# A change to a kernel

A Trainium2 kernel in raw Bass. Each change is traced through the code before it is run; then its result is given, and at the end why.

## The inputs

From the reference program:

~~~python
kernel_name = 'mk_seq_postln_d1_jaxref_r4_a902ff'
_drawn_inputs = setup_inputs
def setup_inputs(seed: int=0):
    np.random.seed(seed)
    _w = jnp.asarray
    def _L0_attn_setup():
        import jax, jax.numpy as jnp
        import numpy as np
        DIM = 256
        N_HEADS = 16
        HEAD_DIM = DIM // N_HEADS
        SCALE = HEAD_DIM ** (-0.5)
        key = jax.random.key(seed)
        k1, k2, k3 = jax.random.split(key, 3)
        x = jax.random.normal(k1, (4, 512, DIM), dtype=jnp.float32)
        w_qkv = jax.random.normal(k2, (DIM, 3 * DIM), dtype=jnp.float32) * DIM ** (-0.5)
        w_proj = jax.random.normal(k3, (DIM, DIM), dtype=jnp.float32) * DIM ** (-0.5)
        b_proj = jnp.zeros((DIM,), dtype=jnp.float32)
        return {'x': x, 'w_qkv': w_qkv, 'w_proj': w_proj, 'b_proj': b_proj}
    _L0_attn_in = _L0_attn_setup()
    def _L0_ffn_setup():
        import jax, jax.numpy as jnp
        import numpy as np
        B, C, D = (2, 512, 256)
        I = 512
        E, K = (8, 2)
        CF = 1.25
        key = jax.random.key(seed)
        k1, k2, k3, k4 = jax.random.split(key, 4)
        scale = 0.02
        return {'hidden_states': jax.random.normal(k1, (B, C, D), jnp.float32), 'Wg': jax.random.normal(k2, (E, D), jnp.float32) * scale, 'W1': jax.random.normal(k3, (E, D, 2 * I), jnp.float32) * scale, 'W2': jax.random.normal(k4, (E, I, D), jnp.float32) * scale}
    _L0_ffn_in = _L0_ffn_setup()
    _d = {'L0_attn_x': _L0_attn_in['x'], 'L0_attn_w_qkv': _L0_attn_in['w_qkv'], 'L0_attn_w_proj': _L0_attn_in['w_proj'], 'L0_attn_b_proj': _L0_attn_in['b_proj'], 'L0_ffn_Wg': _L0_ffn_in['Wg'], 'L0_ffn_W1': _L0_ffn_in['W1'], 'L0_ffn_W2': _L0_ffn_in['W2']}
    _x0 = _d['L0_attn_x']
    _d['L0_attn_x'] = jax.random.normal(jax.random.fold_in(jax.random.key(seed), 1), (32, 512, 256), dtype=_x0.dtype)
    del _x0
    return _d
def setup_inputs(seed=0):
    import zlib
    import numpy as np
    out = dict(_drawn_inputs(seed))
    spreads = {'L0_attn_b_proj': (0.0, 0.1)}
    factors = {'L0_ffn_Wg': 3.652, 'L0_ffn_W1': 3.188, 'L0_ffn_W2': 3.181}
    for name, (base, spread) in spreads.items():
        noise = np.random.default_rng([zlib.crc32(name.encode()), seed]).standard_normal(out[name].shape)
        drawn = base * np.exp(spread * noise) if base else spread * noise
        out[name] = jnp.asarray(drawn.astype(out[name].dtype))
    for name, factor in factors.items():
        out[name] = (out[name] * factor).astype(out[name].dtype)
    return out
~~~

## The kernel

This version passes the check below. Parts that the changes do not touch are left out, as marked.

~~~python
from contextlib import ExitStack
import concourse.bass as bass
from concourse import mybir
P = 128
TILES = 4
SEQ = P * TILES
DIM = 256
KT = DIM // P
HEADS = 16
HD = DIM // HEADS
GROUPS = 4
HG = HEADS // GROUPS
GP = HG * HD
TERMS = 3
STACK = TERMS * HD
AUG = 2
HALF = P // 2
PAIRS = HG // 2
UNITS = HG * TILES
ALL = GROUPS * UNITS
RING = 8
ROWS = 3
EXPERTS = 8
# ... lines 24 to 26 left out
SCALE = HD ** -0.5
EPS = 1e-5
ROW = DIM + 4
C_ID, C_DIFF, C_G1, C_E0 = DIM, DIM + 1, DIM + 2, DIM + 3
COL = 32
FAR = 1 << 20
F32 = mybir.dt.float32
F32R = mybir.dt.float32r
BF16 = mybir.dt.bfloat16
U32 = mybir.dt.uint32
ALU = mybir.AluOpType
ACT = mybir.ActivationFunctionType
# ... lines 39 to 58 stand in the diff
for c_, order_ in enumerate(ORDER):
    for step_ in order_:
        if isinstance(step_, int):
            STEPS.append(("pair", c_ // TILES, HG * (c_ % TILES) + step_))
        else:
            STEPS.append(("values" if step_ == "pv" else "round", c_, step_))
NAMES = [step_[2] for step_ in STEPS if step_[0] == "round"]
OFFSETS = {"xT": 1, "qk": 1, "v": 1, "turn": -1, "oT": -1, "proj": -1, "peak": 0,
# ... lines 67 to 73 stand in the diff
PIECES = [piece_ for n_ in NAMES for piece_ in pieces_of(n_)]
BY_DVE = [piece_ for piece_ in PIECES if piece_[0].rstrip("0123") in BY_DVE_KINDS]
BY_ACT = [piece_ for piece_ in PIECES if piece_ not in BY_DVE]
BANKS = 7
TURNS = []
for kind_, where_, which_ in STEPS:
    if kind_ == "pair":
        TURNS += [("rows", where_ * UNITS + which_), ("cols", where_ * UNITS + which_)]
    elif kind_ == "round":
        TURNS += [("round", piece_) for piece_ in pieces_of(which_)]
PLACE = {turn: i for i, turn in enumerate(TURNS)}
# ... lines 85 to 93 left out
def wait_emptied(engine, s_free, by_and_value):
    by, value = by_and_value
    wait(engine, s_free[by], value)
class Iteration:
    def __init__(self, pair, odd, n_seq, filling=False):
# ... lines 99 to 101 left out
        self.odd = odd % 2
        self.known = isinstance(pair, int)
        self.n_seq = n_seq
    def on(self, offset):
        return not self.known or 0 <= self.b + offset < self.n_seq
    def counted(self, last, shift, items, offset):
        total = 0
        for c in range(-1, self.b + shift + 1):
            for item in items:
                total += 0 <= c + offset(item) < self.n_seq
                if c == self.b + shift and item == last:
# ... lines 113 to 116 left out
    def emptied(self, name, shift=0, piece=-1):
        last = pieces_of(name)[piece]
        by = int(last in BY_DVE)
        return by, self.counted(last, shift, BY_DVE if by else BY_ACT, lambda piece: OFFSET[piece[0]])
    def pairs(self, offset):
        return (self.pair + (self.odd + offset) // 2) * 16 + 16
    def bank(self, turn):
        return (self.b * len(TURNS) + PLACE[turn]) % BANKS
    def before(self, turn):
        i, ago = PLACE[turn] - BANKS, 0
        while True:
            if i < 0:
                i, ago = i + len(TURNS), ago + 1
            kind, which = TURNS[i]
            if self.b - ago < -1:
                return "none", 0, 0
            off = 0 if kind == "rows" else OFFSET[which[0]] if kind == "round" else cols_of(which // UNITS)[1]
# ... lines 134 to 162 left out
def attention(nc, x, w_qkv, w_proj, b_proj, w_gate, x1_dram, table, stacks, probs, weights):
    n_seq = x.shape[0]
    cap = table.shape[0] // EXPERTS
    per = cap // SEQ
    assert cap % SEQ == 0 and per % 2 == 0 and per <= n_seq - 2
# ... lines 168 to 170 left out
    with ExitStack() as ctx:
        def sb(name, shape, dt=F32):
            return ctx.enter_context(nc.sbuf_tensor(name, shape, dt))
# ... lines 174 to 177 left out
        ps = [psum(f"ps{i}", [P, SEQ]) for i in range(BANKS)]
        ps_pv = psum("ps_pv", [P, SEQ])
        ident = sb("ident", [P, P])
        before = sb("before", [P, P], BF16)
# ... lines 182 to 184 left out
        w_in = sb("w_in", [P, KT, 3 * DIM])
        w_qk_hi = sb("w_qk_hi", [P, KT, 4, P], F32R)
        w_qk_lo = sb("w_qk_lo", [P, KT, 4, P], F32R)
        w_v_hi = sb("w_v_hi", [P, KT, DIM], F32R)
        w_v_lo = sb("w_v_lo", [P, KT, DIM], F32R)
        w_out = sb("w_out", [P, KT, DIM])
        bias = sb("bias", [P, DIM])
        gate_rows = sb("gate_rows", [EXPERTS, DIM])
        gate_t = sb("gate_t", [P, KT, COL])
        blank = sb("blank", [P, TILES, ROW])
        xs = [sb(f"xs{i}", [P, TILES, DIM]) for i in range(2)]
        xb = [sb(f"xb{i}", [P, TILES, DIM]) for i in range(2)]
        x_t = sb("x_t", [P, KT, SEQ])
        x_t_hi = sb("x_t_hi", [P, KT, SEQ], F32R)
        x_t_lo = sb("x_t_lo", [P, KT, SEQ], F32R)
        qk = [sb(f"qk{i}", [P, 2, SEQ]) for i in range(2)]
        v_part = sb("v_part", [P, SEQ])
        qk_hi = [sb(f"qk_hi{i}", [P, 4, SEQ], F32R) for i in range(2)]
        qk_lo = [sb(f"qk_lo{i}", [P, 4, SEQ], F32R) for i in range(2)]
        v = [sb(f"v{i}", [P, TILES, HEADS, HD + 1]) for i in range(2)]
        q_stack, k_stack = stacks[:GROUPS], stacks[GROUPS:]
        peak = [sb(f"peak{i}", [P, UNITS]) for i in range(2)]
# ... lines 207 to 214 stand in the diff
        stats = sb("stats", [P, TILES, 6])
        mv = sb("mv", [P, TILES, 2])
        var_eps = sb("var_eps", [P, TILES])
        rstd = sb("rstd", [P, TILES])
        row = [sb(f"row{i}", [P, TILES, ROW]) for i in range(2)]
        x1_t = sb("x1_t", [P, KT, SEQ])
        logit_t = sb("logit_t", [P, SEQ // 2])
        logit = sb("logit", [P, TILES, EXPERTS])
# ... lines 223 to 258 left out
        s_exp = sem("s_exp")
# ... lines 260 to 262 left out
        s_free = [sem("s_free_act"), sem("s_free_dve")]
        s_xhi, s_xlo = sem("s_xhi"), sem("s_xlo")
        s_hi, s_lo = sem("s_hi"), sem("s_lo")
        s_qk, s_v = sem("s_qk"), sem("s_v")
        s_rsum, s_o = sem("s_rsum"), sem("s_o")
# ... lines 268 to 283 left out
        def _(sp):
            sp.dma_start(xs[0][:].rearrange("p t c -> p (t c)"), x_rows[0]).then_inc(s_x[0], 16)
            sp.dma_start(w_in[:], w_qkv.rearrange("(k p) n -> p k n", p=P)).then_inc(s_weights, 16)
            sp.dma_start(w_out[:], w_proj.rearrange("(k p) n -> p k n", p=P)).then_inc(s_weights, 16)
            sp.dma_start(gate_rows[:], w_gate).then_inc(s_weights, 16)
            sp.dma_start(bias[:], b_proj.rearrange("(a n) -> a n", a=1).to_broadcast([P, DIM])).then_inc(s_weights, 16)
            sp.dma_start(xs[1][:].rearrange("p t c -> p (t c)"), x_rows[1]).then_inc(s_x[1], 16)
            def body(it):
                b = it.b
                for s in range(4):
                    g, off = (s + 1) % 4, 0 if s < 3 else 1
                    if it.on(off):
                        wait(sp, s_cols, (b + (off - 1)) * 64 + (UNITS * (g + 1)))
# ... lines 297 to 303 left out
                        for half_ in range(2):
                            part = slice(first + half_ * (GP // 2), first + (half_ + 1) * (GP // 2))
                            for r, (a, c) in enumerate([(hi, hi), (lo, hi), (hi, lo)]):
                                rows = slice(HALF * half_ + HD * r, HALF * half_ + HD * (r + 1))
                                sp.dma_start(q_stack[g][rows].bitcast(F32), a[part, m, :].bitcast(F32)).then_inc(s_stack[g], 16)
                                sp.dma_start(k_stack[g][rows].bitcast(F32), c[part, 2 + m, :].bitcast(F32)).then_inc(s_stack[g], 16)
                    g, off = (s - 1) % 4, 0 if s > 0 else -1
                    if it.on(off):
                        wait_emptied(sp, s_free, it.emptied(f"peak{g}"))
                        for half_ in range(2):
                            rows = slice(HALF * half_ + STACK, HALF * half_ + STACK + AUG)
                            sp.dma_start(q_stack[g][rows].bitcast(F32),
                                         peak_rows[g % 2][half_ * UNITS:(half_ + 1) * UNITS]).then_inc(s_aug[g], 16)
                    if s == 0 and it.on(-2):
                        wait(sp, s_x1, (b - 1) * TILES)
                        settle(sp, s_waited_sp)
                        sp.dma_start(x1_rows[b - 2], row[it.odd][:, :, 0:DIM]).then_inc(s_y, 16)
                    if s == 3 and it.on(2) and not (it.known and b < 0):
                        wait(sp, s_xb, b + 1)
                        settle(sp, s_waited_sp)
                        if it.on(0):
                            sp.wait_ge(s_full, it.full("xT", -1))
                            settle(sp, s_waited_sp)
                        sp.dma_start(xs[it.odd][:].rearrange("p t c -> p (t c)"), x_rows[b + 2]).then_inc(s_x[it.odd], 16)
                    if s == 3 and it.known and b == n_seq:
                        sp.wait_ge(s_pv, n_seq * UNITS)
# ... lines 330 to 340 left out
        def _(pool):
            pool.memset(ident[:], 0.0).then_inc(s_const, 1)
# ... lines 343 to 351 left out
            pool.affine_select(out=ident[:], in_=ident[:], compare_op=ALU.not_equal, fill=1.0, base=0,
# ... lines 353 to 357 left out
            for g in range(GROUPS):
                for half_ in range(2):
                    rows = slice(HALF * half_ + 32, HALF * half_ + HALF)
                    if g + half_ == 0:
                        pool.wait_ge(s_blank, 2)
                    else:
                        pool.wait_ge(s_pad, 2 * g + half_)
                    pool.memset(k_stack[g][rows].bitcast(F32), 1.0).then_inc(s_pad, 1)
            pool.wait_ge(s_pad, 2 * GROUPS)
# ... lines 367 to 372 stand in the diff
                        pool.tensor_copy(x_t_hi[:, n, :], x_t[:, n, :]).then_inc(s_xhi, 1)
                        pool.wait_ge(s_xhi, (b + 1) * KT + (n + 1))
                        pool.tensor_tensor(x_t_lo[:, n, :], x_t[:, n, :], x_t_hi[:, n, :].bitcast(F32),
                                           ALU.subtract).then_inc(s_xlo, 1)
                    par = (it.odd + 1) % 2
                    for n in range(4):
                        wait_emptied(pool, s_free, it.emptied(f"qk{n}"))
                        pool.tensor_tensor(qk[n % 2][:, 0], qk[n % 2][:, 0], qk[n % 2][:, 1], ALU.add).then_inc(s_qk, 1)
                        pool.wait_ge(s_qk, (b + 1) * 4 + (n + 1))
                        pool.tensor_copy(qk_hi[par][:, n, :], qk[n % 2][:, 0]).then_inc(s_hi, 1)
# ... lines 383 to 388 stand in the diff
                    settle(pool, s_waited_pool)
                    for k in range(TOPK):
                        for t in range(TILES):
                            c = k * TILES + t
                            pool.indirect_dma_start(
                                table, bass.IndirectOffsetOnAxis(ap=slot[:, c:c + 1], axis=0), row[it.odd][:, t, :], None,
                                bounds_check=table.shape[0] - 1, oob_is_err=False).then_inc(s_scatter, 16)
                if it.on(-1):
                    pool.wait_ge(s_bn, 8 * b)
                    settle(pool, s_waited_pool)
                    pool.tensor_scalar(var_eps[:], mv[:, :, 1], EPS, None, ALU.add).then_inc(s_pool, 1)
                    pool.wait_ge(s_pool, 2 * b - 1)
                    pool.tensor_tensor(rstd[:], var_eps[:], half[:], ALU.pow).then_inc(s_pool, 1)
                    pool.wait_ge(s_pool, 2 * b)
                    wait(pool, s_scatter, (b - 2) * (16 * TOPK * TILES))
                    wait(pool, s_y, (b - 2) * 16)
                    settle(pool, s_waited_pool)
                    for t in range(0 if it.known and b == n_seq else TILES):
# ... lines 407 to 417 stand in the diff
                        wait_emptied(pool, s_free, it.emptied("proj1"))
                    pool.tensor_tensor(xb[(it.odd + 1) % 2][:], xs[1 - it.odd][:],
                                       bias[:].rearrange("p (a c) -> p a c", a=1).to_broadcast([P, TILES, DIM]),
                                       ALU.add).then_inc(s_xb, 1)
            iterations(pool, n_seq, body, per)
            pool.wait_ge(s_scatter, 16 * TOPK * TILES * n_seq)
        @block.tensor
        def _(pe):
            pe.wait_ge(s_weights, 64)
            pe.wait_ge(s_const, 8)
            for k in range(KT):
                last = pe.transpose(ps[0][:, k * EXPERTS:(k + 1) * EXPERTS], gate_rows[:, k * P:(k + 1) * P],
                                    ident[0:EXPERTS, 0:EXPERTS])
            last.then_inc(s_gate, 1)
# ... lines 432 to 434 left out
            def wait_bank(it, turn):
                kind, which, ago = it.before(turn)
                if kind == "rows":
                    wait(pe, s_max, (it.b - ago) * ALL + (which + 1))
                elif kind == "cols":
                    g, off = cols_of(which // UNITS)
                    wait(pe, s_exp, (it.b + (off - ago)) * ALL + (UNITS * g + which % UNITS + 1))
                elif kind == "round":
                    wait_emptied(pe, s_free, it.emptied(which[0], -ago, which[1]))
            def round_(it, name):
                b = it.b
                banks = [ps[it.bank(("round", piece))] for piece in pieces_of(name)]
                ps_m = banks[0]
                for piece in pieces_of(name):
                    wait_bank(it, ("round", piece))
                kind, n = name.rstrip("0123"), int(name[-1]) if name[-1].isdigit() else 0
                def result_of(earlier, shift=0):
                    wait_emptied(pe, s_free, it.emptied(earlier, shift))
                def turn_halves(tiles):
                    for i, tile in enumerate(tiles):
                        for a, bank in enumerate(banks):
                            part = slice(a * HALF, (a + 1) * HALF)
                            last = pe.transpose(bank[0:tile.shape[1], i * HALF:(i + 1) * HALF], tile[part],
                                                ident[part, part])
                    return last
                if kind == "peak":
                    pe.wait_ge(s_parts, (b + OFFSET[name]) * GROUPS + (n + 1))
                    last = pe.transpose(ps_m[0:2 * UNITS, 0:P], peak_parts[n % 2][:].bitcast(F32), ident[:])
                elif kind == "xT":
                    pe.wait_ge(s_x[1 - it.odd], it.pairs(1))
                    last = turn_halves([xs[1 - it.odd][:, t, k * P:(k + 1) * P] for k in range(KT) for t in range(TILES)])
                elif kind == "qk":
                    if n == 0:
                        pe.wait_ge(s_xlo, (b + 1) * KT + KT)
                    for k in range(KT):
                        for p, (w, tok) in enumerate([(w_qk_hi, x_t_hi), (w_qk_hi, x_t_lo), (w_qk_lo, x_t_hi)]):
                            for a, bank in enumerate(banks):
                                part = slice(a * HALF, (a + 1) * HALF)
# ... lines 473 to 478 stand in the diff
                            for p, (xt, w) in enumerate([(x_t_hi, w_v_hi), (x_t_hi, w_v_lo), (x_t_lo, w_v_hi)]):
                                for a, bank in enumerate(banks):
                                    part = slice(a * HALF, (a + 1) * HALF)
                                    last = pe.matmul(bank[:, t * DIM:(t + 1) * DIM], xt[part, k, tok], w[part, k, :],
# ... lines 483 to 489 stand in the diff
                elif kind == "proj":
                    if n == 0:
                        result_of("oT")
# ... lines 493 to 502 stand in the diff
                elif kind == "logit":
                    result_of("x1T")
                    for h in range(2):
                        for k in range(KT):
                            c = COL * (KT * h + k)
                            last = pe.matmul(ps_m[c:c + COL, 0:2 * P].rearrange("p (c q) -> p c q", c=2), gate_t[:, k, :],
                                             x1_t[:, k, :].rearrange("p (c h q) -> p h c q", c=2, h=2)[:, h],
                                             start=True, stop=True)
                elif kind == "logitT":
                    result_of("logit")
                    for c in range(2):
                        last = pe.transpose(ps_m[:, c * P:(c + 1) * P], logit_t[:, c * P:(c + 1) * P], ident[:])
                else:
                    pe.wait_ge(s_route, (b - 2) * ROUTE + COUNTED)
                    pe.matmul(ps_m[:, 0:EXPERTS], before[:], row_count[:], start=True, stop=False)
                    last = pe.matmul(ps_m[:, 0:EXPERTS], ones[:], carry[:], start=False, stop=True)
                last.then_inc(s_full, 1)
            def body(it):
                b = it.b
                def pair(s, j):
                    n = s * UNITS + j
                    if it.on(0):
# ... lines 525 to 528 left out
                        part = slice(HALF * half_, HALF * half_ + STACK)
                        pe.matmul(ps[it.bank(("rows", n))][:], q_stack[s][part, h, t * P:(t + 1) * P],
                                  k_stack[s][part, h, :], start=True, stop=True).then_inc(s_rows, 1)
                    g, off = cols_of(s)
                    if it.on(off):
# ... lines 534 to 536 left out
                        t, h, half_ = j // HG, j % HG // 2, j % 2
                        part = slice(HALF * half_, HALF * half_ + STACK + AUG)
                        pe.matmul(ps[it.bank(("cols", n))][:], k_stack[g][part, h, t * P:(t + 1) * P],
                                  q_stack[g][part, h, :], start=True, stop=True).then_inc(s_cols, 1)
                def values(c):
# ... lines 542 to 544 left out
                    if it.on(off):
                        if t == 0:
                            wait(pe, s_pvout, (b + off) * GROUPS + g)
                            if g == 0:
                                pe.wait_ge(s_v, (b + off) * 2 + 2)
                        pe.wait_ge(s_exp, (b + off) * 64 + (16 * g + HG * (t + 1)))
                        par = (it.odd + off) % 2
                        for h in range(HG):
                            last = pe.matmul(ps_pv[32 * h:32 * h + HD + 1, :], v[par][:, t, HG * g + h, :],
                                             probs[:, (HG * t + h) % RING, :], start=t == 0, stop=t == TILES - 1)
                        last.then_inc(s_pv, 1)
                for kind, where, which in STEPS:
                    if kind == "pair":
                        pair(where, which)
                    elif kind == "values":
                        values(where)
                    elif it.on(OFFSET[which]):
                        round_(it, which)
            iterations(pe, n_seq, body)
        @block.scalar
        def _(act):
            def body(it):
                b = it.b
                def copy_out(out, in_):
                    act.copy(out, in_).then_inc(s_free[0], 1)
                def by_half(x_t, a):
                    return x_t[:].rearrange("p k (t a q) -> p a (k t) q", a=2, q=HALF)[:, a]
                def empty(name):
                    banks = [ps[it.bank(("round", piece))] for piece in pieces_of(name)]
# ... lines 574 to 580 left out
                    elif kind == "xT":
                        wait(act, s_xlo, b * KT + KT)
                    elif kind == "v":
                        wait(act, s_v, (b + 1) * 2 + n)
                    elif kind == "qk":
                        wait(act, s_lo, (b + 1) * 4 + (n - 1))
                    elif kind == "turn":
                        wait(act, s_o, (b + OFFSET[name]) * GROUPS + n)
                    act.wait_ge(s_full, it.full(name))
                    if kind == "peak":
                        copy_out(peak_rows[n % 2][:], banks[0][0:2 * UNITS, 0:P])
                    elif kind == "qk":
                        for a in range(2):
                            copy_out(qk[n % 2][:, a], banks[a][:])
                    elif kind == "v":
                        copy_out(v[(it.odd + 1) % 2][:, 2 * n:2 * n + 2, :, 0:HD],
                                 banks[0][:].rearrange("p (t h d) -> p t h d", t=2, h=HEADS))
# ... lines 598 to 610 stand in the diff
                        if j % HG == 0:
                            wait(act, s_pv, (b + off) * 16 + (4 * g + j // HG - 1))
                        act.wait_ge(s_cols, (b + off) * 64 + (16 * g + j + 1))
                        act.activation(probs[:, j % RING, :], ps[it.bank(("cols", s * UNITS + j))][:], ACT.Exp,
                                       scale=SCALE).then_inc(s_exp, 1)
                def values_out(s):
                    g, off = cols_of(s - 1) if s else (1, -1)
                    if it.on(off):
                        act.wait_ge(s_pv, (b + off) * 16 + (4 * g + 4))
                        before_ = {0: ("turn0", -1), 1: ("turn1", 0), 2: ("turn2", 0), 3: ("turn3", 0)}[s]
                        if (b + off) * 4 + g > 0:
                            act.wait_ge(s_full, it.full(*before_))
                        act.copy(pv[:], ps_pv[:]).then_inc(s_pvout, 1)
                for kind, where, which in STEPS:
                    if kind == "pair":
                        exponential(where, which)
                        if where == 2 and which == 4 and it.on(-2):
                            act.wait_ge(s_route, (b - 2) * ROUTE + LED)
                            act.activation(e_lead[:], lead[:], ACT.Exp).then_inc(s_lead, 1)
                    elif kind == "round":
                        if pieces_of(which)[0] in BY_ACT and it.on(OFFSET[which]):
                            empty(which)
                    elif where % TILES == 0:
                        values_out(where // TILES)
# ... lines 635 to 640 left out
        def _(dve):
            dve.memset(gate_t[:], 0.0).then_inc(s_zero, 1)
            dve.wait_ge(s_weights, 64)
            def split_weights(part):
                for m in range(4):
                    for g in range(2):
                        for k in range(KT):
                            raw = w_in[:, k, m * P + g * GP:m * P + (g + 1) * GP].rearrange("p (h a r) -> p a r h",
                                                                                            h=PAIRS, a=2)
                            cols = slice(g * GP, (g + 1) * GP)
                            part(*[w[:, k, m, cols].rearrange("p (a r h) -> p a r h", a=2, h=PAIRS)
                                   for w in (w_qk_hi, w_qk_lo)], raw)
                return part(w_v_hi[:], w_v_lo[:], w_in[:, :, 2 * DIM:])
# ... lines 654 to 659 left out
            dve.tensor_copy(gate_t[:, :, 0:EXPERTS],
                            ps[0][:, 0:KT * EXPERTS].rearrange("p (k e) -> p k e", k=KT)).then_inc(s_gate, 1)
            for i in range(2):
                dve.memset(v[i][:, :, :, HD:HD + 1], 1.0)
            dve.memset(ps_pv[:], 0.0)
            dve.memset(carry[:], 0.0)
            dve.memset(count[:, 0, :], 0.0).then_inc(s_zero, 1)
            def body(it):
                b = it.b
                def full(name):
                    dve.wait_ge(s_full, it.full(name))
# ... lines 671 to 687 stand in the diff
                    bank = it.bank(("round", (f"proj{n}", 0)))
# ... lines 689 to 700 stand in the diff
                        dve.bn_stats(stats[:, t, :], y[:, t, :]).then_inc(s_bn, 1)
                def aggregates(n):
                    dve.wait_ge(s_bn, (b - 1) * 8 + (4 * n + 2))
                    settle(dve, s_waited_dve)
                    for t in (2 * n, 2 * n + 1):
                        dve.bn_aggr(mv[:, t, :], stats[:, t, :]).then_inc(s_bn, 1)
# ... lines 707 to 712 left out
                def route_top():
                    full("logitT")
                    bank = it.bank(("round", ("logitT", 0)))
                    halves = ps[bank][:, 0:2 * P].rearrange("p (t k e) -> p t e k", t=TILES, k=KT)
                    dve.tensor_reduce(logit[:], halves[:, :, 0:EXPERTS, :], AX.X, ALU.add).then_inc(s_free[1], 1)
                    wait_emptied(dve, s_free, it.emptied("logitT"))
                    settle(dve, s_waited_dve)
                    for t in range(TILES):
                        link(dve.max(top[:, t, :], logit[:, t, :]))
                def route_experts():
                    linked()
                    settle(dve, s_waited_dve)
                    for t in range(TILES):
                        link(dve.max_index(top_i[:, t, :], top[:, t, :], logit[:, t, :]))
                def route_chosen():
                    linked()
                    link(dve.tensor_copy(chosen[:], top_i[:, :, 0:TOPK].rearrange("p t k -> p k t")))
                def route_hot():
                    linked()
                    link(dve.tensor_tensor(
                        hot[:], number[:].rearrange("p (a e) -> p a e", a=1).to_broadcast([P, TOPK * TILES, EXPERTS]),
                        chosen[:].rearrange("p k (t a) -> p (k t) a", a=1).to_broadcast([P, TOPK * TILES, EXPERTS]),
                        ALU.is_equal))
                def route_both():
                    linked()
                    link(dve.tensor_tensor(both[:], hot[:, 0:TILES, :], hot[:, TILES:, :], ALU.add))
                def route_count(t):
                    linked()
                    link(dve.tensor_tensor(count[:, t, :], count[:, t - 1, :], both[:, t - 1, :], ALU.add))
                def route_total():
                    linked()
                    link(dve.tensor_tensor(row_count[:], count[:, TILES - 1, :], both[:, TILES - 1, :], ALU.add))
                    link(dve.tensor_tensor(lead[:], top[:, :, 1], top[:, :, 0], ALU.subtract))
                def route_place():
                    full("place")
                    bank = it.bank(("round", ("place", 0)))
                    base = ps[bank][:, 0:EXPERTS].rearrange("p (a e) -> p a e", a=1).to_broadcast([P, TILES, EXPERTS])
                    dve.tensor_tensor(pos_all[:], count[:], base, ALU.add).then_inc(s_free[1], 1)
                    link(dve.tensor_tensor(carry[:], carry[:], row_count[:], ALU.add))
                def route_own():
                    wait_emptied(dve, s_free, it.emptied("place"))
                    for k in range(TOPK):
                        link(dve.tensor_tensor(hot_pos[:, k * TILES:(k + 1) * TILES, :],
                                               hot[:, k * TILES:(k + 1) * TILES, :], pos_all[:], ALU.mult))
                def route_pos():
                    linked()
                    link(dve.tensor_reduce(pos[:], hot_pos[:], AX.X, ALU.add))
                def route_slots():
                    linked()
                    link(dve.tensor_scalar(over[:], pos[:], float(cap), float(FAR), ALU.is_ge, ALU.mult))
                    link(dve.scalar_tensor_tensor(slot_f[:], chosen[:].rearrange("p k t -> p (k t)"), float(cap),
                                                  pos[:], ALU.mult, ALU.add))
                def route_sum():
# ... lines 766 to 768 left out
                    link(dve.tensor_tensor(slot[:], slot_f[:], over[:], ALU.add))
                def route_gates(n):
                    if n == 0:
                        dve.wait_ge(s_lead, b - 1)
                        link(dve.tensor_scalar(e_sum[:], e_lead[:], 1.0, None, ALU.add))
                        return
                    linked()
                    if n == 1:
                        link(dve.reciprocal(g0[:], e_sum[:]))
                    elif n == 2:
                        link(dve.tensor_tensor(row[it.odd][:, :, C_G1], e_lead[:], g0[:], ALU.mult))
                    else:
                        link(dve.tensor_tensor(row[it.odd][:, :, C_DIFF], g0[:], row[it.odd][:, :, C_G1], ALU.subtract))
                        dve.tensor_copy(row[it.odd][:, :, C_E0], chosen[:, 0, :])
# ... lines 783 to 796 stand in the diff
                        dve.wait_ge(s_rows, b * ALL + (n + 1))
                        if j == 0:
                            wait(dve, s_parts, b * GROUPS + (s - 1))
                        half_, h, t = rows_unit(j)
                        u = (half_ * PAIRS + h) * TILES + t
                        dve.tensor_reduce(peak[s % 2][:, u:u + 1], ps[it.bank(("rows", n))][:], AX.X, ALU.max,
                                          negate=True).then_inc(s_max, 1)
                def peaks(s, part):
                    g, off = (s - 1) % 4, 0 if s > 0 else -1
                    if it.on(off):
                        parts = peak_parts[g % 2][:].rearrange("p (a r u) -> p a r u", a=2, r=AUG)
                        heads = peak[g % 2][:].rearrange("p (a u) -> p a u", a=2)
                        if part == 0:
                            if (b + off, g) >= (0, 2):
                                dve.wait_ge(s_full, it.full(f"peak{(g - 2) % 4}", -1 if g in (0, 3) else 0))
                            dve.wait_ge(s_max, b * ALL + s * UNITS)
# ... lines 813 to 815 left out
                            dve.tensor_tensor(parts[:, :, 1], heads, parts[:, :, 0].bitcast(F32),
                                              ALU.subtract).then_inc(s_parts, 1)
                for kind, where, which in STEPS:
                    if kind == "pair":
                        if (where, which) in route and it.on(-2):
                            route[where, which][0](*route[where, which][1:])
# ... lines 822 to 828 stand in the diff
                    elif kind == "round" and it.on(OFFSET[which]):
                        if which.startswith("proj"):
                            project(int(which[-1]))
                        elif which == "logitT":
                            route_top()
                        elif which == "place":
                            route_place()
                if it.known and b == n_seq:
# ... lines 837 to 839 left out
                    for t in range(TILES):
                        dve.tensor_scalar(row[1 - it.odd][:, t, 0:DIM], y[:, t, :], mv[:, t, 0:1], rstd[:, t:t + 1],
                                          ALU.subtract, ALU.mult).then_inc(s_x1, 1)
            iterations(dve, n_seq, body)
            for i, (raw_w, hi, lo) in enumerate(weights.pieces(0)):
                dve.wait_ge(s_whi, i + 1)
                dve.tensor_tensor(lo, raw_w, hi.bitcast(F32), ALU.subtract).then_inc(s_wlo, 1)
def experts(nc, table, weights, x1_dram):
    cap = table.shape[0] // EXPERTS
    per = cap // SEQ
    n_chunks = EXPERTS * per
    n_tokens = x1_dram.shape[0]
    assert cap % SEQ == 0 and per % 2 == 0 and EXPERTS % 2 == 0 and EXPERTS > 4 and per > 2
    WIDTH = DIM // QUARTERS
    chunk_x = table[:, 0:DIM].rearrange("(n b j) (a c) -> n a j b c", b=SEQ // BLOCK, j=BLOCK, a=QUARTERS)
    chunk_meta = table[:, DIM:ROW].rearrange("(n t p) c -> n p t c", p=P, t=TILES)
    with ExitStack() as ctx:
        def sb(name, shape, dt=F32):
            return ctx.enter_context(nc.sbuf_tensor(name, shape, dt))
# ... lines 859 to 862 left out
        ps_hid = [psum(f"ps_hid{i}", [P, 2, SEQ]) for i in range(2)]
        ps_out = psum("ps_out", [P, TILES, DIM])
        quarters = [sb(f"quarters{i}", [P, SEQ // BLOCK, WIDTH]) for i in range(2)]
        meta_rows = [sb(f"meta_rows{i}", [P, TILES, ROW - DIM]) for i in range(2)]
        turned = sb("turned", [P, KT, SEQ])
        x_hi = [sb(f"x_hi{i}", [P, KT, SEQ], F32R) for i in range(2)]
        x_lo = [sb(f"x_lo{i}", [P, KT, SEQ], F32R) for i in range(2)]
        w1_hi, w1_lo, w2_hi, w2_lo = weights.w1_hi, weights.w1_lo, weights.w2_hi, weights.w2_lo
        act_in = [sb(f"act_in{i}", [P, SEQ]) for i in range(2)]
        hid = [sb(f"hid{i}", [P, SEQ]) for i in range(2)]
        h_hi = [sb(f"h_hi{i}", [P, FT, SEQ], F32R) for i in range(2)]
        h_lo = [sb(f"h_lo{i}", [P, FT, SEQ], F32R) for i in range(2)]
        out = [sb(f"out{i}", [P, TILES, DIM]) for i in range(2)]
# ... lines 876 to 885 left out
        s_xlo = sem("s_xlo")
# ... lines 887 to 946 left out
        def _(pool):
            def add_out(buf, n):
# ... lines 949 to 951 left out
                for t in range(TILES):
                    pool.indirect_dma_start(
                        x1_dram, bass.IndirectOffsetOnAxis(ap=token[buf][:, t:t + 1], axis=0), out[buf][:, t, :], None,
                        bounds_check=n_tokens - 1, oob_is_err=False, compute_op=ALU.add).then_inc(s_add, 16)
# ... lines 956 to 969 left out
        def _(pe):
            def hidden(c, f):
                wait(pe, s_mul, c.n * FT + (f - 1))
                for part in range(2):
                    cols = slice(part * FF + f * P, part * FF + (f + 1) * P)
                    i = 0
                    for k in range(KT):
                        for w, xx in ((w1_hi, x_hi), (w1_lo, x_hi), (w1_hi, x_lo)):
                            last = pe.matmul(ps_hid[f % 2][:, part, :], w[c.par][k][:, cols], xx[c.odd][:, k, :],
                                             start=i == 0, stop=i == 3 * KT - 1)
                            i += 1
                last.then_inc(s_hid, 1)
            def output(par, buf, n):
                wait(pe, s_scaled, n * TILES)
                pe.wait_ge(s_hlo, n * FT + FT)
                for t in range(TILES):
                    i = 0
                    for f in range(FT):
                        for hh, w in ((h_hi, w2_hi), (h_hi, w2_lo), (h_lo, w2_hi)):
                            last = pe.matmul(ps_out[:, t, :], hh[buf][:, f, t * P:(t + 1) * P], w[par][:, f, :],
                                             start=i == 0, stop=i == 3 * FT - 1)
                            i += 1
                last.then_inc(s_out, 1)
            def body(k):
                if k.lead and not k.odd:
                    wait(pe, s_w, k.e * W_PIECES)
                pe.wait_ge(s_xlo, k.n * KT + KT)
# ... lines 997 to 1042 left out
        def _(dve):
            dve.memset(expert_no[:], -1.0).then_inc(s_eno, 1)
            def turn(buf, n, loads):
                dve.wait_ge(s_rows[buf], loads)
                wait(dve, s_xlo, n * KT)
# ... lines 1048 to 1050 left out
            def low_x(buf, n):
                for k in range(KT):
                    dve.wait_ge(s_xhi, n * KT + (k + 1))
                    dve.tensor_tensor(x_lo[buf][:, k, :], turned[:, k, :], x_hi[buf][:, k, :].bitcast(F32),
                                      ALU.subtract).then_inc(s_xlo, 1)
            def product(c, f):
                dve.wait_ge(s_gelu, c.n * FT + (f + 1))
                wait(dve, s_hlo, c.n * FT + (f - 1))
                dve.tensor_tensor(hid[f % 2][:], ps_hid[f % 2][:, 1, :], act_in[f % 2][:],
                                  ALU.mult).then_inc(s_mul, 1)
# ... lines 1061 to 1064 left out
            def meta(c):
                if c.lead and not c.odd:
                    dve.wait_ge(s_eno, c.e + 1)
                    dve.tensor_scalar(expert_no[:], expert_no[:], 1.0, None, ALU.add).then_inc(s_eno, 1)
# ... lines 1069 to 1072 left out
                dve.scalar_tensor_tensor(gate_part[:], r[:, :, C_E0 - DIM], expert_no[:, 0:1], r[:, :, C_DIFF - DIM],
                                         ALU.is_equal, ALU.mult).then_inc(s_gp, 1)
                dve.wait_ge(s_gp, c.n + 1)
                dve.tensor_tensor(gate[c.odd][:], gate_part[:], r[:, :, C_G1 - DIM], ALU.add)
                dve.tensor_copy(token[c.odd][:], r[:].bitcast(U32)[:, :, C_ID - DIM]).then_inc(s_meta, 1)
# ... lines 1078 to 1093 left out
def final_norm(nc, y_dram, out_dram):
# ... lines 1095 to 1098 left out
    with ExitStack() as ctx:
        def sb(name, shape, dt=F32):
            return ctx.enter_context(nc.sbuf_tensor(name, shape, dt))
# ... lines 1102 to 1144 left out
        def _(pool):
            pool.memset(half[:], -0.5).then_inc(s_half, 1)
            pool.wait_ge(s_half, 1)
            def body(i, r, q):
# ... lines 1149 to 1151 left out
                pool.tensor_scalar(var_eps[r][:], mv[r][:, :, 1], EPS, None, ALU.add).then_inc(s_eps, 1)
# ... lines 1153 to 1156 left out
        def _(dve):
            def statistics(i, r, q):
# ... lines 1159 to 1165 left out
            def normalise(i, r, q):
                dve.wait_ge(s_rstd, i + 1)
                wait(dve, s_store[r], q * 16)
                for t in range(TILES):
                    dve.tensor_scalar(z[r][:, t, :], y[r][:, t, :], mv[r][:, t, 0:1], rstd[r][:, t:t + 1],
                                      ALU.subtract, ALU.mult).then_inc(s_norm, 1)
# ... lines 1172 to 1211 left out
~~~

## The check

Each version is built for the chip and then run in the instruction-level simulator with its race detector on. The run must end, and the outputs must be finite and agree with the reference within bounds. A version can fail by a data race, a semaphore race, a deadlock, NaN or inf, wrong values, a read of memory that it has not written, or a refusal by the build. The simulator fills memory that was never written with NaN and refuses most reads of bytes that still belong to an earlier tile.

## Change 1, to the kernel above

~~~diff
--- before.py
+++ after.py
@@ -39,20 +39,20 @@
 AX = mybir.AxisListType
 ORDER = [
     [0, 1, "xT", 2, 3, "pv"],
-    [0, 1, "turn1", 2, 3, "peak3", "pv"],
     [0, 1, "x1T", 2, 3, "pv"],
-    [0, 1, 2, 3, "logit", "pv"],
-    [0, 1, "qk0", 2, 3, "logitT", "pv"],
-    [0, 1, "turn2", 2, 3, "peak0", "pv"],
+    [0, 1, "turn1", "peak3", 2, 3, "pv"],
+    [0, 1, "qk0", 2, 3, "logit", "pv"],
     [0, 1, "qk1", 2, 3, "pv"],
+    [0, 1, "peak0", "logitT", 2, 3, "pv"],
+    [0, 1, "turn2", 2, 3, "pv"],
     [0, 1, "qk2", 2, 3, "pv"],
-    [0, 1, "qk3", 2, 3, "place", "pv"],
-    [0, 1, "turn3", 2, 3, "peak1", "pv"],
+    [0, 1, "qk3", 2, 3, "pv"],
+    [0, 1, "v0", 2, 3, "place", "pv"],
+    [0, 1, "turn3", "peak1", 2, 3, "pv"],
     [0, 1, "oT", 2, 3, "pv"],
     [0, 1, "proj0", 2, 3, "pv"],
     [0, 1, "proj1", 2, 3, "pv"],
-    [0, 1, "turn0", 2, 3, "peak2", "pv"],
-    [0, 1, "v0", 2, 3, "pv"],
+    [0, 1, "turn0", "peak2", 2, 3, "pv"],
     [0, 1, "v1", 2, 3, "pv"],
 ]
 STEPS = []
@@ -67,7 +67,7 @@
            "x1T": -2, "logit": -2, "logitT": -2, "place": -2}
 OFFSET = {n: OFFSETS[n.rstrip("0123")] for n in NAMES}
 OFFSET["turn0"], OFFSET["peak3"] = 0, -1
-HALVED = ("xT", "x1T", "oT", "turn", "qk", "v", "proj")
+HALVED = ("xT", "x1T", "oT", "qk", "v")
 BY_DVE_KINDS = ("proj", "place", "logitT")
 def pieces_of(name):
     return [(name, i) for i in range(2 if name.rstrip("0123") in HALVED else 1)]
@@ -207,8 +207,8 @@
         peak_parts = [sb(f"peak_parts{i}", [P, 2 * UNITS], F32R) for i in range(2)]
         peak_rows = [sb(f"peak_rows{i}", [2 * UNITS, P]) for i in range(2)]
         pv = sb("pv", [P, SEQ])
-        pv_t = sb("pv_t", [P, 2, TILES * HALF])
-        rsum = sb("rsum", [P, 2, UNITS // 2])
+        pv_t = sb("pv_t", [P, SEQ])
+        rsum = sb("rsum", [P, UNITS])
         o = sb("o", [P, TILES, DIM])
         o_t = sb("o_t", [P, KT, SEQ])
         y = sb("y", [P, TILES, DIM])
@@ -367,6 +367,11 @@
             pool.wait_ge(s_weights, 64)
             def body(it):
                 b = it.b
+                def add_values(n):
+                    wait_emptied(pool, s_free, it.emptied(f"v{n}"))
+                    values = v[(it.odd + 1) % 2][:, 2 * n:2 * n + 2, :, 0:HD]
+                    pool.tensor_tensor(values, values, v_part[:].rearrange("p (t h d) -> p t h d", t=2, h=HEADS),
+                                       ALU.add).then_inc(s_v, 1)
                 if it.on(1):
                     for n in range(KT):
                         wait_emptied(pool, s_free, it.emptied("xT"))
@@ -383,6 +388,8 @@
                         pool.wait_ge(s_hi, (b + 1) * 4 + (n + 1))
                         pool.tensor_tensor(qk_lo[par][:, n, :], qk[n % 2][:, 0], qk_hi[par][:, n, :].bitcast(F32),
                                            ALU.subtract).then_inc(s_lo, 1)
+                if it.on(1):
+                    add_values(0)
                 if it.on(-2):
                     pool.wait_ge(s_slot, b - 1)
                     pool.wait_ge(s_fill, (b - 1) * (16 * EXPERTS) if it.filling else 16 * EXPERTS * per)
@@ -407,11 +414,7 @@
                         pool.tensor_scalar(row[1 - it.odd][:, t, 0:DIM], y[:, t, :], mv[:, t, 0:1], rstd[:, t:t + 1],
                                            ALU.subtract, ALU.mult).then_inc(s_x1, 1)
                 if it.on(1):
-                    for n in range(2):
-                        wait_emptied(pool, s_free, it.emptied(f"v{n}"))
-                        values = v[(it.odd + 1) % 2][:, 2 * n:2 * n + 2, :, 0:HD]
-                        pool.tensor_tensor(values, values, v_part[:].rearrange("p (t h d) -> p t h d", t=2, h=HEADS),
-                                           ALU.add).then_inc(s_v, 1)
+                    add_values(1)
                 if it.on(1):
                     pool.wait_ge(s_x[1 - it.odd], it.pairs(1))
                     if it.on(-1):
@@ -473,6 +476,8 @@
                                 last = pe.matmul(bank[:], w[part, k, n, :], tok[part, k, :], start=k + p == 0,
                                                  stop=(k, p) == (KT - 1, 2))
                 elif kind == "v":
+                    if n == 0:
+                        pe.wait_ge(s_xlo, (b + 1) * KT + KT)
                     for t in range(2):
                         tok = slice((2 * n + t) * P, (2 * n + t + 1) * P)
                         for k in range(KT):
@@ -483,7 +488,8 @@
                                                      start=k + p == 0, stop=(k, p) == (KT - 1, 2))
                 elif kind == "turn":
                     pe.wait_ge(s_pvout, (b + OFFSET[name]) * GROUPS + (n + 1))
-                    last = turn_halves([pv[:, t * P:(t + 1) * P] for t in range(TILES)])
+                    for t in range(TILES):
+                        last = pe.transpose(ps_m[:, t * P:(t + 1) * P], pv[:, t * P:(t + 1) * P], ident[:])
                 elif kind == "oT":
                     pe.wait_ge(s_o, (b + OFFSET["oT"]) * GROUPS + GROUPS)
                     last = turn_halves([o[:, t, k * P:(k + 1) * P] for k in range(KT) for t in range(TILES)])
@@ -493,10 +499,8 @@
                     for t in range(2):
                         tok = slice((2 * n + t) * P, (2 * n + t + 1) * P)
                         for k in range(KT):
-                            for a, bank in enumerate(banks):
-                                part = slice(a * HALF, (a + 1) * HALF)
-                                last = pe.matmul(bank[:, t * DIM:(t + 1) * DIM], o_t[part, k, tok], w_out[part, k, :],
-                                                 start=k == 0, stop=k == KT - 1)
+                            last = pe.matmul(ps_m[:, t * DIM:(t + 1) * DIM], o_t[:, k, tok], w_out[:, k, :],
+                                             start=k == 0, stop=k == KT - 1)
                 elif kind == "x1T":
                     pe.wait_ge(s_x1, (b - 1) * TILES)
                     last = turn_halves([row[it.odd][:, t, k * P:(k + 1) * P] for k in range(KT) for t in range(TILES)])
@@ -598,13 +602,12 @@
                         copy_out(v_part[:], banks[1][:])
                     elif kind == "logit":
                         copy_out(logit_t[:], banks[0][:, 0:2 * P])
+                    elif kind == "turn":
+                        copy_out(pv_t[:], banks[0][:])
                     else:
                         for a in range(2):
-                            if kind == "turn":
-                                copy_out(pv_t[:, a], banks[a][:, 0:TILES * HALF])
-                            else:
-                                copy_out(by_half({"xT": x_t, "x1T": x1_t, "oT": o_t}[kind], a),
-                                         banks[a][:].rearrange("p (i q) -> p i q", q=HALF))
+                            copy_out(by_half({"xT": x_t, "x1T": x1_t, "oT": o_t}[kind], a),
+                                     banks[a][:].rearrange("p (i q) -> p i q", q=HALF))
                 def exponential(s, j):
                     g, off = cols_of(s)
                     if it.on(off):
@@ -671,17 +674,13 @@
                 def turn(name, g):
                     beta = b + OFFSET[name]
                     dve.wait_ge(s_free[0], it.emptied(name)[1])
-                    sums = pv_t[:].rearrange("p a (u d) -> p a u d", d=32)
-                    dve.reciprocal(rsum[:], sums[:, :, :, HD]).then_inc(s_rsum, 1)
+                    dve.reciprocal(rsum[:], pv_t[:].rearrange("p (u d) -> p u d", d=32)[:, :, HD]).then_inc(s_rsum, 1)
                     dve.wait_ge(s_rsum, beta * GROUPS + (g + 1))
-                    for a in range(2):
-                        part = slice(g * GP + a * (GP // 2), g * GP + (a + 1) * (GP // 2))
-                        last = dve.tensor_tensor(
-                            o[:, :, part].rearrange("p t (h d) -> p t h d", h=2),
-                            pv_t[:, a].rearrange("p (t h d) -> p t h d", t=TILES, h=2)[:, :, :, 0:HD],
-                            rsum[:, a].rearrange("p (t h e) -> p t h e", t=TILES, e=1).to_broadcast([P, TILES, 2, HD]),
-                            ALU.mult)
-                    last.then_inc(s_o, 1)
+                    dve.tensor_tensor(
+                        o[:, :, g * GP:(g + 1) * GP].rearrange("p t (h d) -> p t h d", h=HG),
+                        pv_t[:].rearrange("p (t h d) -> p t h d", t=TILES, h=HG)[:, :, :, 0:HD],
+                        rsum[:].rearrange("p (t h a) -> p t h a", t=TILES, a=1).to_broadcast([P, TILES, HG, HD]),
+                        ALU.mult).then_inc(s_o, 1)
                 def project(n):
                     beta = b - 1
                     full(f"proj{n}")
@@ -689,12 +688,8 @@
                     tt = slice(2 * n, 2 * n + 2)
                     if n == 0:
                         wait(dve, s_x1, beta * TILES)
-                    other = it.bank(("round", (f"proj{n}", 1)))
                     dve.tensor_tensor(y[:, tt, :], ps[bank][:].rearrange("p (t c) -> p t c", t=2),
                                       xb[(it.odd + 1) % 2][:, tt, :], ALU.add).then_inc(s_free[1], 1)
-                    wait_emptied(dve, s_free, it.emptied(f"proj{n}", 0, 0))
-                    dve.tensor_tensor(y[:, tt, :], ps[other][:].rearrange("p (t c) -> p t c", t=2),
-                                      y[:, tt, :], ALU.add).then_inc(s_free[1], 1)
                 def statistics(n):
                     wait_emptied(dve, s_free, it.emptied(f"proj{n}"))
                     for t in (2 * n, 2 * n + 1):
@@ -783,14 +778,13 @@
                         link(dve.tensor_copy(row[it.odd][:].bitcast(U32)[:, :, C_ID], token[:]))
                         linked()
                         dve.tensor_scalar(token[:], token[:], float(SEQ), None, ALU.add).then_inc(s_slot, 1)
-                norm = {(3, 2): (statistics, 0), (3, 3): (aggregates, 0),
-                        (3, 6): (statistics, 1), (3, 7): (aggregates, 1)}
-                route = {(1, 6): (route_experts,), (1, 7): (route_chosen,), (1, 9): (route_hot,),
-                         (1, 10): (route_both,), (1, 11): (route_count, 1), (1, 13): (route_count, 2),
-                         (1, 14): (route_count, 3), (1, 15): (route_total,),
-                         (2, 6): (route_own,), (2, 7): (route_pos,), (2, 9): (route_slots,), (2, 10): (route_sum,),
-                         (2, 11): (route_gates, 0), (2, 13): (route_gates, 1), (2, 14): (route_gates, 2),
-                         (2, 15): (route_gates, 3)}
+                norm = {(3, 4): (statistics, 0), (3, 5): (aggregates, 0),
+                        (3, 8): (statistics, 1), (3, 9): (aggregates, 1)}
+                route = {(1, 9): (route_experts,), (1, 10): (route_chosen,), (1, 11): (route_hot,),
+                         (1, 12): (route_both,), (1, 13): (route_count, 1), (1, 14): (route_count, 2),
+                         (1, 15): (route_count, 3), (2, 1): (route_total,), (2, 9): (route_own,), (2, 10): (route_pos,),
+                         (2, 11): (route_slots,), (2, 12): (route_sum,), (2, 13): (route_gates, 0),
+                         (2, 14): (route_gates, 1), (2, 15): (route_gates, 2), (3, 1): (route_gates, 3)}
                 def reduction(s, j):
                     if it.on(0):
                         n = s * UNITS + j
@@ -822,7 +816,7 @@
                         reduction(where, which)
                         if which in (1, 2):
                             peaks(where, which - 1)
-                        if which == 7 and it.on(-1 if where < 3 else 0):
+                        if which == 11 and it.on(-1 if where < 3 else 0):
                             turn(f"turn{(where + 1) % 4}", (where + 1) % 4)
                         if (where, which) in norm and it.on(-1):
                             norm[where, which][0](norm[where, which][1])
~~~

### Trace

1. Hunks in order.
 - ORDER: rounds move. x1T goes 2→1, turn1/peak3 1→2, qk0 4→3, qk1 6→4, logitT 4→5 (beside peak0), turn2 5→6, v0 14→9, turn3/peak1 9→10, oT/proj0/proj1 each one later, turn0/peak2 13→14.
 - HALVED: turn and proj drop to one piece, so one bank of the seven each.
 - `pv_t` becomes [P, 512] and `rsum` [P, 16].
 - Pool: `add_values(0)` runs straight after the qk loop, `add_values(1)` at the old place. `v`, `v_part`, `s_v`.
 - PE: v0 gains an `s_xlo` wait; turn uses full 128x128 transposes; proj uses K=128 matmuls.
 - ACT: one `copy_out` per turn.
 - DVE: one multiply per turn, one add per proj, `norm`/`route` keys move, turn at j=11.

2. Bank arithmetic. Pieces: xT 2, x1T 2, oT 2, turn 4, qk 8, v 4, proj 2, peak 4, logit, logitT, place: 31. TURNS is 128+31=159, formerly 165. Neither divides by 7 (159%7=5, 165%7=4), so the rotation between iterations did not rest on a multiple of 7 before. `PLACE`, `before`, `counted`, `emptied` are all derived from STEPS, so the waits follow the new order. The body of `iterations` is left out; nothing printed ties it to 165.

3. Turn round shapes. `pe.transpose(ps_m[:, t*P:(t+1)*P], pv[:, t*P:(t+1)*P], ident[:])` writes 4x128=512 fp32 columns, 2048 bytes, exactly one bank. pv rows are 32*h+d with 17 live, the rest zero from `dve.memset(ps_pv[:], 0.0)`. After the transpose a column is t*128+32h+d. `"p (u d) -> p u d", d=32` gives 16 units u=4t+h; index HD=16 is the denominator. `rsum` holds 16 values, viewed (t h a) with h=HG=4. Output `o[:, :, g*64:(g+1)*64]` splits into h=4, d=16. Shapes agree, and head order matches `HG * g + h` in values.

4. Turn ordering. values_out(0) at c=0 takes g=1 of b-1; turn1 at c=2 waits `s_pvout` (b-1)*4+2. values_out(1) at c=4 waits full(turn1): issued at c=2. turn2 at 6, values_out(2) at 8, turn3 at 10, values_out(3) at 12, turn0 at 14, values_out(0) of the next iteration at c=0 waits turn0 with shift -1. Every turn lies between its copy and the next copy. DVE handles a turn at j=11, the last pair of chunks 2, 6, 10, 14; the round precedes j=10 there. ACT empties it before exponential 10, so DVE waits on nothing behind itself. `pv_t` reuse is closed by `wait(act, s_o, ...)`, since the single multiply now carries the s_o increment.

5. Is `o` overwritten under oT? oT at c=11 waits s_o (b-1)*4+4, the last being turn3 at (2,11), one step before chunk 11. The next writer is turn0 at (3,11); DVE has passed `full("proj0")` at c=12, which PE issues after oT, and matmuls complete in program order as the Trainium skill's TensorE page states.

6. v0 at chunk 9 is the bold move: does it overwrite `v` still in use? It writes v[(b+1)%2], the buffer of b-1. values_out(2) at c=8 waits s_pv (b-1)*16+16, so values(8) holds the last reading (g=3, t=3) of b-1. ACT executes that wait before it reaches v0 in chunk 9, and then waits `s_full`. Had v0 stood at chunk 7 this would race; at 9 it is ordered. Later values of iteration b use v[b%2].

7. `v_part` and `s_v`. ACT v0 waits s_v (b+1)*2, the previous add_values(1); v1 waits (b+1)*2+1, which add_values(0) raises. Pool now reaches add_values(0) before the scatter, after qk3 (chunk 8), so no cycle: v0 needs xT, done at chunk 0. The added PE wait `(b + 1) * KT + KT` is the same as qk0's. PE values with g=0 wait s_v b*2+2, met in iteration b-1. The x_t_hi parts read by v1 at c=15 are rewritten only after the next xT round is emptied, which follows v1 on PE.

8. Proj. `start=k == 0` for t=0 then t=1: the second start clears the bits of the whole bank, but t=0's k=0,1 group is finished, so no partial sum is lost. Contraction over all 128 partitions of o_t and w_out equals the former two halves summed. DVE adds one PSUM and one SBUF input, legal. The removed inner wait only ordered the second add after the first. `emptied("proj0")` now names piece 0, so statistics still wait for the last y write, and Pool's `emptied("proj1")` still guards xb. The `s_x1` wait at n==0 stays.

9. Norm keys. project(0) is after (3,1), statistics(0) at (3,4), aggregates(0) at (3,5), project(1) after (3,5), statistics(1) at (3,8), aggregates(1) at (3,9). s_bn steps 2, 4, 6, 8; the waits 2 and 6 agree. Pool waits 8*b.

10. x1T at chunk 1 needs s_x1 (b-1)*4, raised by Pool at the end of iteration b-1 after (3,9). Pool's path there waits add_values(0), the scatter and older s_y/s_scatter, none needing the next iteration's PE work. logit at 3 waits result_of("x1T"), logitT at 5 waits logit.

11. Route. logitT is handled after (1,5); experts at (1,9). The sequence of links is unchanged: count3 at (1,15), total at (2,1), place after (2,7), own at (2,9). PE's place waits COUNTED, produced by (2,1) at the latest. ACT's exp at (2,4) waits LED; DVE's (2,1) does not depend on it. gates(0) at (2,13) follows, gates(3) at (3,1), then s_slot lets Pool scatter. The linked lines inside route_sum are left out.

12. Peaks. peak3 at c=2 feeds columns of g=3 in s=1; peak0 at 5 feeds s=2; peak1 at 10 feeds s=3; peak2 at 14 feeds the next s=0. DVE makes parts at j=1,2 of the same stage, earlier each time. The reuse waits (peak1 before peak3, with shift -1 for g 0 and 3) still name the preceding occurrence. SP's stages take the peaks in this order, so no head-of-line cycle appears.

13. qk0 at chunk 3: `qk_hi[par]` last fed b-1's g=3 stack, copied at s=2 of b-1 and needed by PE's rows at s=3, well before. `qk[n % 2]` is guarded by the s_lo wait.

14. Weighing: no fault appears in shapes, counts or orders. The riskiest access is the v0 copy into v[(b+1)%2], closed by the values_out(2) line `act.wait_ge(s_pv, (b + off) * 16 + (4 * g + 4))` one chunk before. The residue is in left-out lines of `before` and `iterations`. The forecast is a pass.

Verdict before the run: it passes the check (chance of passing: 86 in 100).

### Result

The version passed the check.

## Why change 1 passed

A near version failed with a data race:

~~~text
RaceCondition: Single-core race (core 0)
WRITE(v0) without proper synchronization with prior op READ(v0) which is PE instruction #484, but this WRITE is only synchronized with PE instructions through #466.
Prior Instruction I-6000 :  PE Matmult wait:S[s_exp]>=52 out=[dt.float32@ps_pv_set:[[512, 17], [1, 512]]] in=[dt.float32@probs_set:[[4096, 128], [1, 512]], dt.float32@v0_set+204:[[1088, 128], [1, 17]]] start_tensor_calc=True stop_tensor_calc=False tile_size=(128, 32) tile_position=(0, 0) 
[cut]
~~~

From that version to this one:

~~~diff
--- before.py
+++ after.py
@@ -42,11 +42,11 @@
     [0, 1, "x1T", 2, 3, "pv"],
     [0, 1, "turn1", "peak3", 2, 3, "pv"],
-    [0, 1, "v0", 2, 3, "pv"],
     [0, 1, "qk0", 2, 3, "logit", "pv"],
-    [0, 1, "logitT", "peak0", 2, 3, "pv"],
+    [0, 1, "qk1", 2, 3, "pv"],
+    [0, 1, "peak0", "logitT", 2, 3, "pv"],
     [0, 1, "turn2", 2, 3, "pv"],
-    [0, 1, "qk1", 2, 3, "pv"],
     [0, 1, "qk2", 2, 3, "pv"],
-    [0, 1, "qk3", 2, 3, "place", "pv"],
+    [0, 1, "qk3", 2, 3, "pv"],
+    [0, 1, "v0", 2, 3, "place", "pv"],
     [0, 1, "turn3", "peak1", 2, 3, "pv"],
     [0, 1, "oT", 2, 3, "pv"],
@@ -382,6 +382,4 @@
                     par = (it.odd + 1) % 2
                     for n in range(4):
-                        if n == 1:
-                            add_values(0)
                         wait_emptied(pool, s_free, it.emptied(f"qk{n}"))
                         pool.tensor_tensor(qk[n % 2][:, 0], qk[n % 2][:, 0], qk[n % 2][:, 1], ALU.add).then_inc(s_qk, 1)
@@ -391,4 +389,6 @@
                         pool.tensor_tensor(qk_lo[par][:, n, :], qk[n % 2][:, 0], qk_hi[par][:, n, :].bitcast(F32),
                                            ALU.subtract).then_inc(s_lo, 1)
+                if it.on(1):
+                    add_values(0)
                 if it.on(-2):
                     pool.wait_ge(s_slot, b - 1)
~~~

The easiest break was v0's early refill of `v[(it.odd + 1) % 2]`, which still holds the values of b-1. The near version placed "v0" in chunk 3 and raced.

Its message decodes with printed code. `wait:S[s_exp]>=52` is 16*3 + 4*1, so g=3, t=0 of b=0. `v0_set+204` is 12*17, head 12 of tile 0. The message does not name the engine of the unordered write, but #466 is qk0's last matmul in iteration 1, through which Pool is ordered when it reaches `add_values(0)` between qk0 and qk1: the write is Pool's in-place add there. In chunk 3 ACT's latest `s_pv` wait, at j=12 of stage 0, asks only for 10; that read belongs to group 13. PE is covered through #466, the read is #484.

In this version "v0" stands in chunk 9. Before it ACT has passed values_out(2): `act.wait_ge(s_pv, (b + off) * 16 + (4 * g + 4))`, which is (b-1)*16+16: every read of that buffer. The copy overwrites tiles 0 and 1 only, so `wait(act, s_pv, (b + off) * 16 + (4 * g + j // HG - 1))` at j=12 of stage 1, (b-1)*16+14, already covers it.

The `add_values(0)` move belongs to it: left between qk0 and qk1, Pool would wait for v0 while ACT's qk3 waits for `s_lo` (not run). The rule, that a rewrite of bytes which another engine reads needs synchronization covering every earlier read of them, comes from the message.

On a chip. No chip run of this version is shown, and a pass in the simulator leaves that open.

The trace in hindsight. The forecast was right. Step 6 decided it, naming the buffer and the closing wait.

Step 6 has one false sentence: "Had v0 stood at chunk 7 this would race". v0 writes `2 * n:2 * n + 2`, tiles 0 and 1; ACT's wait at j=12, in chunk 7 ahead of "v0", demands (b-1)*16+14, which includes g=3, t=1. The near version's race was at chunk 3. Chunk 7 is not run.

Steps 6 and 13 rested partly on left-out lines: `cols_of`, the placing of `values`, and PE's wait for the stacks. Step 2 left `iterations` open and step 11 `route_sum`; the pass settles these for the simulator.

To carry over. When a reordering moves a refill of a double-buffered tensor earlier, find the last read of exactly the slices it overwrites and the wait on the writing engine whose count includes that read. Check too that the helper engine's waits moved in the same order.
